# A change to a kernel

A Trainium2 kernel in Tile. Each change is traced through the code before it is run; then its result is given, and at the end why.

## The inputs

From the reference program:

~~~python
kernel_name = 'mk_xattn_seq_d1_seqx_r4_64a91f'
~~~

The reference program's inputs, by name, type and shape:

~~~text
x: float32 [16, 112, 320]
ctx_2048: float32 [16, 375, 512]
fside_S_0: float32 [112]
L0_xattn_W_q: float32 [320, 320]
L0_xattn_W_k: float32 [512, 320]
L0_xattn_W_v: float32 [512, 320]
L0_xattn_W_k_ip: float32 [512, 320]
L0_xattn_W_v_ip: float32 [512, 320]
L0_xattn_W_out: float32 [320, 320]
L0_xattn_b_out: float32 [320]
~~~

## The kernel

This version passes the check below.

~~~python
from contextlib import ExitStack
import concourse.bass as bass
import concourse.tile as tile
from concourse import mybir
from concourse.masks import make_identity
from concourse._compat import with_exitstack
F32 = mybir.dt.float32
F32R = mybir.dt.float32r
BF16 = mybir.dt.bfloat16
AF = mybir.ActivationFunctionType
ALU = mybir.AluOpType
AX = mybir.AxisListType
PSUM = bass.MemoryType.PSUM
S, C, E, H, DH = 112, 320, 512, 20, 16
TT, NI = 371, 4
TP = TT + 1
XW = NI + TP
EK = E // 128
CK = ((0, 128), (1, 128), (2, 64))
T0 = (0, 116, 244)
TN = (116, 128, 127)
TE = (116, 244, 372)
US = 264
UO = DH + NI
UW = 2 * US + UO + TE[2]
MC = 4
LEAD = 10
STEP = 980.0
EPS = 1e-12
DBG = True
@with_exitstack
def xattn_kernel(ctx: ExitStack, tc: tile.TileContext, x, xT, cT, ipT, ipN, fs,
                 wq, wk, wv, wki, wvi, wo, bo, sel, msk, out):
    nc = tc.nc
    NB = x.shape[0]
    NH = NB * H
    NTOK = ipN.shape[0]
    pe, act, dve, pool, sp = nc.tensor, nc.scalar, nc.vector, nc.gpsimd, nc.sync
    ctx.enter_context(tc.manual_schedule())
    cp = ctx.enter_context(tc.tile_pool(name="cp", bufs=1))
    p1 = ctx.enter_context(tc.tile_pool(name="p1", bufs=1))
    p2 = ctx.enter_context(tc.tile_pool(name="p2", bufs=2))
    p3 = ctx.enter_context(tc.tile_pool(name="p3", bufs=3))
    pn_pool = ctx.enter_context(tc.tile_pool(name="pn", bufs=LEAD + 2))
    psS = ctx.enter_context(tc.tile_pool(name="psS", bufs=2, space=PSUM))
    psT = ctx.enter_context(tc.tile_pool(name="psT", bufs=1, space=PSUM))
    psZ = ctx.enter_context(tc.tile_pool(name="psZ", bufs=2, space=PSUM))
    psM = ctx.enter_context(tc.tile_pool(name="psM", bufs=1, space=PSUM))
    psA = ctx.enter_context(tc.tile_pool(name="psA", bufs=2, space=PSUM))
    todo = {}
    now = [0]
    def at(delay, eng, fn):
        todo.setdefault((now[0] + delay, eng), []).append(fn)
    def run(eng):
        for fn in todo.pop((now[0], eng), []):
            fn()
    def run_all():
        while todo:
            for eng in "avp":
                run(eng)
            now[0] += 1
    class Chain:
        LAG = {"vv": 0, "va": 1, "vm": 2, "vp": 1, "av": 1, "am": 2, "aa": 0, "ma": 0, "mv": 0, "mm": 0,
               "pv": 2, "pp": 1, "pm": 1, "ap": 1, "mp": 1, "pa": 1}
        def __init__(self):
            self.ops, self.ready, self.last = [], 0, None
        def add(self, *ops):
            if not self.ops:
                self.last = None
            self.ops.extend(ops)
        def take(self, eng):
            if not self.ops or self.ops[0][0] != eng:
                return None
            if self.last and now[0] < self.last[1] + self.LAG[self.last[0] + eng]:
                return None
            op = self.ops.pop(0)
            op[1]()
            self.last = (eng, now[0])
            return op[2] if len(op) > 2 else 0
        def drain(self):
            while self.ops:
                self.ops.pop(0)[1]()
    mq, gq, dq = Chain(), Chain(), Chain()
    def trickle(n=1):
        for _ in range(n):
            for q in (mq, gq, dq):
                if q.take("v") is not None:
                    break
    def pA():
        return psA.tile([128, 512], F32, tag="A", name="pa")
    def pM():
        return psM.tile([128, 512], F32, tag="M", name="pm")
    def pcopy(dst, src):
        pool.tensor_scalar(dst, src, 1.0, 1.0, ALU.mult, ALU.mult)
    def slot(u):
        return u[:, 0:3 * US].rearrange("p (k w) -> p k w", w=US)[:, :, 0:DH]
    ident = cp.tile([128, 128], F32, name="ident")
    make_identity(nc, ident)
    identb = cp.tile([128, 128], BF16, name="identb")
    dve.tensor_copy(identb, ident)
    half = cp.tile([128, H], F32, name="half")
    dve.memset(half, 0.5)
    KS = [cp.tile([99, H, XW], BF16, name=f"KS{i}") for i in range(2)]
    QS = [cp.tile([99, H * S + 16], BF16, name=f"QS{i}") for i in range(2)]
    QV = [t[:, 0:H * S].rearrange("p (h s) -> p h s", s=S) for t in QS]
    PL = [cp.tile([128, 3, 128], BF16, name=f"PL{i}") for i in range(3)]
    U = [[cp.tile([128, 2, UW], F32R, name=f"U{i}{j}") for j in range(2)] for i in range(2)]
    Ub = [[cp.tile([128, UW], BF16, name=f"Ub{i}{j}") for j in range(2)] for i in range(2)]
    def fill_constants():
        for t in KS:
            pool.memset(t[96:99], 1.0)
        for t in QS:
            dve.memset(t[0:96, H * S:], 0.0)
        for t in PL:
            dve.memset(t[:, :, S:128], 0.0)
        for i in range(2):
            dve.memset(U[i][0][:, :, UO + TE[0]:US].bitcast(F32), 0.0)
            dve.memset(Ub[i][0][:, UO + TE[0]:US], 0.0)
    def load_split(w, nk, nm):
        rows = w.shape[0]
        raw = p2.tile([128, 4, C], F32, tag="V", name="wraw")
        full = rows // 128
        sp.dma_start(raw[:, 0:full, :], w[0:128 * full].rearrange("(k p) c -> p k c", p=128))
        if rows % 128:
            sp.dma_start(raw[0:rows % 128, full, :], w[128 * full:rows])
        hi = cp.tile([128, nk, C], F32R, name=nm + "h")
        lo = cp.tile([128, nk, C], F32R, name=nm + "l")
        for (p, k0, k1) in ((128, 0, full), (rows % 128, full, full + 1)):
            if p and k1 > k0:
                act.copy(hi[0:p, k0:k1], raw[0:p, k0:k1])
                dve.tensor_tensor(lo[0:p, k0:k1], raw[0:p, k0:k1], hi[0:p, k0:k1].bitcast(F32), ALU.subtract)
        return hi, lo
    fst = cp.tile([S, 1], F32, name="fst")
    bob = cp.tile([S, C], F32, name="bob")
    mskt = cp.tile([80, C], F32, name="mskt")
    iph = cp.tile([128, EK, NTOK], F32R, name="iph")
    ipl = cp.tile([128, EK, NTOK], F32R, name="ipl")
    kip = cp.tile([128, 3, 3, NTOK], BF16, name="kip")
    vip = cp.tile([NTOK, C], F32, name="vip")
    def image_tokens():
        ipTt = p1.tile([128, EK, NTOK], F32, tag="ah", name="ipTt")
        sp.dma_start(ipTt, ipT.rearrange("(k p) t -> p k t", p=128))
        ipNt = p1.tile([NTOK, E], F32, tag="qp", name="ipNt")
        sp.dma_start(ipNt, ipN)
        ss = cp.tile([NTOK, 1], F32, name="ss")
        ipj = p1.tile([NTOK, E], F32, tag="xl", name="ipj")
        dve.scalar_tensor_tensor(out=ipj, in0=ipNt, scalar=1.0, in1=ipNt, op0=ALU.mult, op1=ALU.mult, accum_out=ss)
        pool.tensor_tensor(ss, ss, half[0:NTOK, 0:1], ALU.pow)
        dve.tensor_scalar(ss, ss, EPS, None, ALU.max)
        dve.reciprocal(ss, ss)
        dve.tensor_scalar(ipj, ipNt, ss, None, ALU.mult)
        pt = pA()
        for k in range(EK):
            pe.transpose(pt[:, k * NTOK:(k + 1) * NTOK], ipj[:, k * 128:(k + 1) * 128], ident[0:NTOK, 0:NTOK])
        ptv = pt[:, 0:EK * NTOK].rearrange("p (k t) -> p k t", k=EK)
        act.copy(iph, ptv)
        dve.tensor_tensor(ipl, ptv, iph.bitcast(F32), ALU.subtract)
        wraw = p2.tile([128, 4, C], F32, tag="V", name="wraw")
        sp.dma_start(wraw, wki.rearrange("(k p) c -> p k c", p=128))
        for mt, m in CK:
            ps = pA()
            for k in range(EK):
                pe.matmul(ps[0:m, 0:NTOK], wraw[:, k, 128 * mt:128 * mt + m], ipTt[:, k], start=k == 0, stop=k == EK - 1)
            act.copy(kip[0:m, mt, 0], ps[0:m, 0:NTOK])
            r1 = p1.tile([128, NTOK], F32, tag="kr", name="kr")
            dve.tensor_tensor(r1[0:m], ps[0:m, 0:NTOK], kip[0:m, mt, 0], ALU.subtract)
            dve.tensor_copy(kip[0:m, mt, 1], r1[0:m])
            dve.tensor_tensor(kip[0:m, mt, 2], r1[0:m], kip[0:m, mt, 1], ALU.subtract)
        wraw = p2.tile([128, 4, C], F32, tag="V", name="wraw")
        sp.dma_start(wraw, wvi.rearrange("(k p) c -> p k c", p=128))
        ps = pA()
        for k in range(EK):
            pe.matmul(ps[0:NTOK, 0:C], ipTt[:, k], wraw[:, k], start=k == 0, stop=k == EK - 1)
        act.copy(vip, ps[0:NTOK, 0:C])
    V, QP, RAW, XR, XS = {}, {}, {}, {}, {}
    NM, LS, IPS, ZT, QQ, RL, N2 = {}, {}, {}, {}, {}, {}, {}
    PN, PF, PH, SP_, ZP, TPs = {}, {}, {}, {}, {}, {}
    ready = set()
    seen = {"T": -1, "Z": -1, "K": -1, "U": -1, "M": -1}
    def fetch_ctx(b):
        for k in range(EK):
            raw = p1.tile([128, TP], F32, tag="craw", name="craw", bufs=4)
            sp.dma_start(raw, cT[b, 128 * k:128 * k + 128])
            RAW[b, k] = raw
    def fetch_x(g):
        w = min(2, NB - 2 * g) * S
        raw = p1.tile([128, 3, 2 * S], F32, tag="xr", name="xr")
        sp.dma_start(raw[:, 0:2, 0:w], xT[0:256, 2 * g * S:2 * g * S + w].rearrange("(k p) t -> p k t", p=128))
        sp.dma_start(raw[0:64, 2, 0:w], xT[256:320, 2 * g * S:2 * g * S + w])
        XR[g] = raw
    def qsplit(g):
        w = min(2, NB - 2 * g) * S
        raw = XR.pop(g)
        xh = p1.tile([128, 3, 2 * S], F32R, tag="xh", name="xh")
        xl = p1.tile([128, 3, 2 * S], F32R, tag="xl", name="xl")
        XS[g] = xh, xl
        for k0, k1, p in ((0, 2, 128), (2, 3, 64)):
            at(0, "a", lambda k0=k0, k1=k1, p=p: act.copy(xh[0:p, k0:k1, 0:w], raw[0:p, k0:k1, 0:w]))
            at(0, "v", lambda k0=k0, k1=k1, p=p: dve.tensor_tensor(
                xl[0:p, k0:k1, 0:w], raw[0:p, k0:k1, 0:w], xh[0:p, k0:k1, 0:w].bitcast(F32), ALU.subtract))
        at(0, "p", lambda: ready.add(("x", g)))
    def qproj(g):
        w = min(2, NB - 2 * g) * S
        while ("x", g) not in ready:
            yield -1
        xh, xl = XS.pop(g)
        QP[g] = qp = p1.tile([128, 3, 3, 2 * S], BF16, tag="qp", name="qp")
        for mt, m in CK:
            ps = pA()
            n = 0
            for k, p in CK:
                for a, b in ((WQh, xh), (WQl, xh), (WQh, xl)):
                    pe.matmul(ps[0:m, 0:w], a[0:p, k, 128 * mt:128 * mt + m], b[0:p, k, 0:w], start=n == 0, stop=n == 8)
                    n += 1
                    yield 105
            def evac(mt=mt, m=m, ps=ps):
                r1 = p1.tile([128, 2 * S], F32, tag="qr", name="qr", bufs=2)
                q1, q2, q3 = (qp[0:m, mt, j, 0:w] for j in range(3))
                at(0, "a", lambda: act.activation(q1, ps[0:m, 0:w], AF.Copy, scale=0.25))
                at(0, "v", lambda: dve.scalar_tensor_tensor(out=r1[0:m, 0:w], in0=ps[0:m, 0:w], scalar=0.25, in1=q1,
                                                            op0=ALU.mult, op1=ALU.subtract))
                at(1, "a", lambda: act.copy(q2, r1[0:m, 0:w]))
                at(1, "p", lambda: pool.tensor_tensor(q3, r1[0:m, 0:w], q2, ALU.subtract))
            evac()
    def qstack(b):
        qp, c0 = QP[b // 2], (b % 2) * S
        assert seen["T"] >= H * (b - 1) - 1
        for mt, m in CK:
            for r, c in enumerate((0, 0, 1, 1, 0, 2)):
                sp.dma_start(out=QV[b % 2][16 * r:16 * r + 16, 8 * mt:8 * mt + m // 16], in_=qp[0:m, mt, c, c0:c0 + S])
    Xh = [p1.tile([128, XW], F32R, tag=f"Xh{k}", name=f"Xh{k}") for k in range(EK)]
    Xl = [p1.tile([128, XW], F32R, tag=f"Xl{k}", name=f"Xl{k}") for k in range(EK)]
    def split(b, k):
        raw = RAW.pop((b, k))
        e, n = ((pool, "p") if k % 2 else (dve, "v"))
        at(0, "a", lambda: act.copy(Xh[k][:, NI:XW], raw))
        at(0, "a", lambda: act.copy(Xh[k][:, 0:NI], iph[:, k, NI * b:NI * b + NI]))
        at(0, n, lambda: e.tensor_tensor(Xl[k][:, NI:XW], raw, Xh[k][:, NI:XW].bitcast(F32), ALU.subtract))
        at(0, "p", lambda: pcopy(Xl[k][:, 0:NI], ipl[:, k, NI * b:NI * b + NI].bitcast(F32)))
        at(0, "p", lambda: ready.add((b, k)))
        if k == EK - 1 and b + 1 < NB:
            at(2, "p", lambda: fetch_ctx(b + 1))
    def kvg(b):
        if b % 2 == 0:
            qsplit(b // 2)
        if b % 2 == 0:
            yield from qproj(b // 2)
            if 2 * (b // 2 + 1) < NB:
                at(2, "p", lambda: fetch_x(b // 2 + 1))
        for mt, m in CK:
            ps = pA()
            n = 0
            for k in range(EK):
                while (b, k) not in ready:
                    yield -1
                for a, x_ in ((WKh, Xh), (WKl, Xh), (WKh, Xl)):
                    pe.matmul(ps[0:m, 0:TP], a[:, k, 128 * mt:128 * mt + m], x_[k][:, NI:XW], start=n == 0, stop=n == 11)
                    n += 1
                    yield 158
            def evac(mt=mt, m=m, ps=ps):
                kp = p2.tile([128, 3, XW], BF16, tag="kp", name="kp")
                r1 = p1.tile([128, TP], F32, tag="kr1", name="kr1", bufs=2)
                k1, k2, k3 = (kp[0:m, j, NI:XW] for j in range(3))
                def stack(*rows):
                    assert seen["T"] >= H * (b - 1) - 1
                    for r, c in rows:
                        sp.dma_start(out=KS[b % 2][16 * r:16 * r + 16, 8 * mt:8 * mt + m // 16, :], in_=kp[0:m, c, :])
                at(0, "a", lambda: act.copy(k1, ps[0:m, 0:TP]))
                at(0, "v", lambda: dve.tensor_tensor(r1[0:m], ps[0:m, 0:TP], k1, ALU.subtract))
                at(0, "p", lambda: pcopy(kp[0:m, :, 0:NI], kip[0:m, mt, :, NI * b:NI * b + NI]))
                at(0, "p", lambda: stack((0, 0), (2, 0), (5, 0)))
                at(1, "a", lambda: act.copy(k2, r1[0:m]))
                at(1, "p", lambda: pool.tensor_tensor(k3, r1[0:m], k2, ALU.subtract))
                at(1, "p", lambda: stack((1, 1), (3, 1)))
                at(2, "p", lambda: stack((4, 2)))
                if mt == 2:
                    at(2, "p", lambda: (seen.update(K=b), DBG and print("K", b, "at step", now[0])))
                if mt == 0:
                    at(2, "p", lambda: qstack(b))
            while mt == 0 and seen["T"] < H * (b - 1) - 1:
                yield -1
            evac()
        while seen["Z"] < H * (b - 1) - 1:
            yield -1
        V[b] = Vt = p2.tile([128, 3, C], F32, tag="V", name="V")
        u, ub = U[b % 2][0], Ub[b % 2][0]
        for t in range(3):
            c0, w = NI + T0[t], NI + TE[t]
            ps = pA()
            n = 0
            for k in range(EK):
                for a, x_ in ((Xh, Xh), (Xh, Xl), (Xl, Xh)):
                    pe.matmul(ps[:, 0:w], a[k][:, c0:c0 + 128], x_[k][:, 0:w], start=n == 0, stop=n == 11)
                    n += 1
                    yield max(w / 2.4, 107)
            def evac(t=t, c0=c0, w=w, ps=ps):
                s0 = US * t + DH
                hi, lo = u[:, 0, s0:s0 + w], u[:, 1, s0:s0 + w]
                for (d0, d1, sc) in ((0, c0, 1.0), (c0, w, 0.5)):
                    at(0, "a", lambda d0=d0, d1=d1, sc=sc: act.activation(hi[:, d0:d1], ps[:, d0:d1], AF.Copy, scale=sc))
                    at(0, "v", lambda d0=d0, d1=d1, sc=sc: dve.scalar_tensor_tensor(
                        out=lo[:, d0:d1], in0=ps[:, d0:d1], scalar=sc, in1=hi[:, d0:d1].bitcast(F32),
                        op0=ALU.mult, op1=ALU.subtract))
                at(1, "p", lambda: pcopy(ub[:, s0:s0 + w], hi.bitcast(F32)))
            evac()
            ps = pA()
            n = 0
            for k in range(EK):
                for a, x_ in ((Xh, WVh), (Xh, WVl), (Xl, WVh)):
                    pe.matmul(ps[:, 0:C], a[k][:, c0:c0 + 128], x_[:, k], start=n == 0, stop=n == 11)
                    n += 1
                    if t == 2 and n % 3 == 0 and b + 1 < NB:
                        split(b + 1, k)
                    yield 135
            at(0, "a", lambda t=t, ps=ps: act.copy(Vt[:, t], ps[:, 0:C]))
        def last():
            slots_hi(H * b)
            slots_lo(H * b)
            pool.dma_start(out=U[b % 2][1], in_=u)
            sp.dma_start(out=Ub[b % 2][1], in_=ub)
            seen["U"] = b
            if DBG: print("U", b, "at step", now[0])
        at(1, "p", last)
    def scores_mm(i):
        b, h = divmod(i, H)
        SP_[i] = ps = psS.tile([128, 512], F32, tag="S", name="pss")
        pe.matmul(ps[:, 0:NI + TT], QS[b % 2][0:96, h * S:h * S + 128], KS[b % 2][0:96, h, 0:NI + TT],
                  start=True, stop=True)
    def scores_max(i):
        b, h = divmod(i, H)
        if h == 0:
            NM[b] = p3.tile([S, H], F32, tag="nm", name="nm")
            LS[b] = p3.tile([S, H], F32, tag="ls", name="ls")
        dve.tensor_reduce(NM[b][:, h:h + 1], SP_[i][0:S, NI:NI + TT], AX.X, ALU.max, negate=True)
        if h % MC == MC - 1:
            max_rows(i)
    def scores_ip(i):
        b, h = divmod(i, H)
        if h == 0:
            IPS[b] = p3.tile([S, H, NI], F32, tag="ips", name="ips")
        act.copy(IPS[b][:, h], SP_[i][0:S, 0:NI])
    def scores_exp(i):
        b, h = divmod(i, H)
        PN[i] = pn = pn_pool.tile([S, TP], F32, tag="pn", name="pn")
        act.activation(pn[:, 0:TT], SP_.pop(i)[0:S, NI:NI + TT], AF.Exp, bias=NM[b][:, h:h + 1],
                       accum_out=LS[b][:, h:h + 1])
    def max_rows(i):
        b, h = divmod(i, H)
        h0 = h - MC + 1
        nmv = NM[b][:, h0:h + 1]
        m3 = p2.tile([S, 3, MC], BF16, tag="m3", name="m3")
        r = p2.tile([S, MC], F32, tag="mr", name="mr")
        mT = p2.tile([3 * MC, S], BF16, tag="mT", name="mT")
        box = []
        def tr():
            box.append(psM.tile([128, 1024], BF16, tag="M", name="pm"))
            pe.transpose(box[0][0:3 * MC, 0:S], m3.rearrange("p a b -> p (a b)"), identb[0:S, 0:S])
        def ev():
            act.copy(mT, box[0][0:3 * MC, 0:S])
            sp.dma_start(out=QV[b % 2][96:99, h0:h + 1], in_=mT)
            seen["M"] = i
        mq.add(("v", lambda: dve.tensor_copy(m3[:, 0], nmv)),
               ("v", lambda: dve.tensor_tensor(r, nmv, m3[:, 0], ALU.subtract)),
               ("v", lambda: dve.tensor_copy(m3[:, 1], r)),
               ("v", lambda: dve.tensor_tensor(m3[:, 2], r, m3[:, 1], ALU.subtract)),
               ("m", tr, 100), ("a", ev))
    def probs_mm(i):
        b, h = divmod(i, H)
        assert seen["M"] >= i
        seen["T"] = i
        TPs[i] = pt = psT.tile([128, 512], F32, tag="T", name="pt")
        for k in range(3):
            pe.matmul(pt[:, k * S:(k + 1) * S], KS[b % 2][0:99, h, NI + T0[k]:NI + T0[k] + 128],
                      QV[b % 2][0:99, h], start=True, stop=True)
    def probs_exp(i):
        PF[i] = pf = p2.tile([128, 3, S], F32, tag="pf", name="pf")
        act.activation(pf, TPs.pop(i)[:, 0:3 * S].rearrange("p (k s) -> p k s", k=3), AF.Exp)
    def probs_hi(i):
        ph = p2.tile([128, 3, S], F32R, tag="ph", name="ph", bufs=3)
        dve.tensor_copy(ph, PF[i])
        PH[i] = (ph, PL[i % 3])
    def probs_lo(i):
        ph, pl = PH[i]
        pool.tensor_tensor(pl[:, :, 0:S], PF.pop(i), ph.bitcast(F32), ALU.subtract)
    def slots_hi(i):
        b, h = divmod(i, H)
        u, ub = U[b % 2][i % 2], Ub[b % 2][i % 2]
        vs = V[b][:, :, DH * h:DH * h + DH]
        act.copy(slot(u[:, 0]), vs)
        act.copy(slot(ub), vs)
    def slots_lo(i):
        b, h = divmod(i, H)
        u = U[b % 2][i % 2]
        vs = V[b][:, :, DH * h:DH * h + DH]
        pool.tensor_tensor(slot(u[:, 1]), vs, slot(u[:, 0]).bitcast(F32), ALU.subtract)
    PLAN = (("l", 2), ("h0", 2), ("h0", 0), ("l", 1), ("h1", 2), ("h0", 1), ("h1", 1), ("h1", 0), ("l", 0))
    def mix_mm(i):
        b, h = divmod(i, H)
        ph, pl = PH.pop(i)
        seen["Z"] = i
        u, ub = U[b % 2][i % 2], Ub[b % 2][i % 2]
        ZP[i] = z = psZ.tile([128, 512], F32, tag="Z", name="pz")
        for n, (kind, k) in enumerate(PLAN):
            w, kk, c0 = UO + TE[k], TN[k], US * k
            st, sto = n == 0, n == len(PLAN) - 1
            if kind == "l":
                pe.matmul(z[:, 0:w], pl[0:kk, k], ub[0:kk, c0:c0 + w], start=st, stop=sto)
            else:
                pe.matmul(z[0:S, 0:w], ph[0:kk, k], u[0:kk, int(kind[1]), c0:c0 + w], start=st, stop=sto)
    def mix_out(i):
        b, h = divmod(i, H)
        if h == 0:
            QQ[b] = p2.tile([S, H], F32, tag="qq", name="qq")
        z = ZP.pop(i)
        jk = p1.tile([S, TT], BF16, tag="jk", name="jk")
        dve.scalar_tensor_tensor(out=jk, in0=z[0:S, UO:UO + TT], scalar=1.0, in1=PN.pop(i)[:, 0:TT],
                                 op0=ALU.mult, op1=ALU.mult, accum_out=QQ[b][:, h:h + 1])
        if h % 5 == 4:
            norm(b, h - 4)
    def mix_text(i):
        b, h = divmod(i, H)
        if h == 0:
            ZT[b] = p2.tile([S, H, UO], F32, tag="zt", name="zt")
        act.copy(ZT[b][:, h], ZP[i][0:S, 0:UO])
    def norm(b, h0):
        if h0 == 0:
            RL[b] = p2.tile([S, H], F32, tag="rl", name="rl")
            N2[b] = p2.tile([S, H], F32, tag="n2", name="n2")
        hs = slice(h0, h0 + 5)
        rl, n2, ls, qq = RL[b][:, hs], N2[b][:, hs], LS[b][:, hs], QQ[b][:, hs]
        gq.add(("v", lambda: dve.reciprocal(rl, ls)),
               ("v", lambda: dve.scalar_tensor_tensor(out=n2, in0=qq, scalar=2.0, in1=rl, op0=ALU.mult, op1=ALU.mult)),
               ("v", lambda: dve.tensor_tensor(n2, n2, rl, ALU.mult)),
               ("v", lambda: dve.tensor_scalar(n2, n2, 0.0, None, ALU.max)),
               ("p", lambda: pool.tensor_tensor(n2, n2, half[0:S, 0:5], ALU.pow)))
    def finish(b):
        zt, ips, rl, n2 = ZT.pop(b), IPS.pop(b), RL.pop(b), N2.pop(b)
        fu = p2.tile([S, H, NI], F32, tag="fu", name="fu")
        m4 = p2.tile([S, H], F32, tag="m4", name="m4")
        xt = p1.tile([S, C], F32, tag="xt", name="xt")
        at_ = p1.tile([S, H, DH], F32, tag="at", name="at")
        atf = at_.rearrange("p h d -> p (h d)")
        selt = p1.tile([NTOK, 80], F32, tag="selt", name="selt")
        vbd = p1.tile([80, C], F32, tag="vbd", name="vbd")
        pipT = p1.tile([80, S], F32, tag="pipT", name="pipT")
        ah = p1.tile([128, 3, S], F32R, tag="ah", name="ah")
        al = p1.tile([128, 3, S], F32R, tag="al", name="al")
        ps = {}
        def bc(t, n):
            return t.unsqueeze(2).to_broadcast((S, H, n))
        def start():
            sp.dma_start(selt, sel[:, 80 * b:80 * b + 80])
            sp.dma_start(xt, x[b])
            dve.tensor_tensor(at_, zt[:, :, 0:DH], bc(rl, DH), ALU.mult)
        def vmm():
            ps["v"] = pM()
            pe.matmul(ps["v"][0:80, 0:C], selt, vip, start=True, stop=True)
        def tr1():
            ps["t"] = pM()
            pe.transpose(ps["t"][0:80, 0:S], fu.rearrange("p h n -> p (h n)"), ident[0:S, 0:S])
        def imm():
            ps["i"] = pM()
            pe.matmul(ps["i"][0:S, 0:C], pipT, vbd, start=True, stop=True)
        def tr2():
            ps["a"] = pM()
            for k, p in CK:
                pe.transpose(ps["a"][0:p, k * S:(k + 1) * S], atf[:, 128 * k:128 * k + p], ident[0:S, 0:S])
        def src(k0, k1, p):
            return ps["a"][0:p, k0 * S:k1 * S].rearrange("p (k s) -> p k s", s=S)
        def ahi():
            act.copy(ah[:, 0:2], src(0, 2, 128))
            act.copy(ah[0:64, 2:3], src(2, 3, 64))
        def alo(k0, k1, p):
            dve.tensor_tensor(al[0:p, k0:k1], src(k0, k1, p), ah[0:p, k0:k1].bitcast(F32), ALU.subtract)
        def omm():
            ps["o"] = pM()
            n = 0
            for a, w in ((ah, WOh), (ah, WOl), (al, WOh)):
                for k, p in CK:
                    pe.matmul(ps["o"][0:S, 0:C], a[0:p, k], w[0:p, k], start=n == 0, stop=n == 8)
                    n += 1
        def end():
            dve.tensor_tensor(xt, ps["o"][0:S, 0:C], xt, ALU.add)
            sp.dma_start(out[b], xt)
        tt, ts = dve.tensor_tensor, dve.tensor_scalar
        dq.add(
            ("v", start),
            ("p", lambda: pool.tensor_tensor(xt, xt, bob, ALU.add)),
            ("m", vmm, 540),
            ("v", lambda: tt(vbd, ps["v"][0:80, 0:C], mskt, ALU.mult)),
            ("v", lambda: ts(n2, n2, EPS, None, ALU.max)),
            ("v", lambda: dve.reciprocal(n2, n2)),
            ("v", lambda: dve.scalar_tensor_tensor(out=n2, in0=n2, scalar=0.5, in1=rl, op0=ALU.mult, op1=ALU.mult)),
            ("v", lambda: tt(fu, zt[:, :, DH:UO], bc(n2, NI), ALU.mult)),
            ("v", lambda: tt(fu, fu, ips, ALU.add)),
            ("v", lambda: dve.tensor_reduce(m4, fu, AX.X, ALU.max)),
            ("v", lambda: tt(fu, fu, bc(m4, NI), ALU.subtract)),
            ("a", lambda: act.activation(fu, fu, AF.Exp)),
            ("v", lambda: dve.tensor_reduce(m4, fu, AX.X, ALU.add)),
            ("v", lambda: dve.reciprocal(m4, m4)),
            ("v", lambda: ts(m4, m4, fst, None, ALU.mult)),
            ("v", lambda: tt(fu, fu, bc(m4, NI), ALU.mult)),
            ("m", tr1, 110),
            ("a", lambda: act.copy(pipT, ps["t"][0:80, 0:S])),
            ("m", imm, 540),
            ("v", lambda: tt(atf, ps["i"][0:S, 0:C], atf, ALU.add)),
            ("m", tr2, 340),
            ("a", ahi),
            ("v", lambda: alo(0, 2, 128)),
            ("v", lambda: alo(2, 3, 64)),
            ("m", omm, 1200),
            ("v", end),
        )
    fetch_ctx(0)
    WKh, WKl = load_split(wk, 4, "wk")
    fetch_x(0)
    WQh, WQl = load_split(wq, 3, "wq")
    fill_constants()
    sp.dma_start(fst, fs)
    sp.dma_start(bob, bo.to_broadcast((S, C)))
    sp.dma_start(mskt, msk)
    image_tokens()
    WVh, WVl = load_split(wv, 4, "wv")
    WOh, WOl = load_split(wo, 3, "wo")
    for k in range(EK):
        split(0, k)
    run_all()
    for _ in kvg(0):
        run_all()
    run_all()
    def prep_all():
        for b in range(1, NB):
            yield from kvg(b)
    a_gen = prep_all()
    for j in range(min(LEAD, NH)):
        scores_mm(j)
        scores_ip(j)
        scores_max(j)
        scores_exp(j)
        if j >= MC:
            mq.drain()
    for j in range(2):
        probs_mm(j)
        probs_exp(j)
        probs_hi(j)
        probs_lo(j)
    def force(what, b):
        if seen[what] < b:
            print("late", what, b)
            while seen[what] < b:
                if next(a_gen, -1) < 0:
                    for key in sorted(todo, key=lambda k: (k[0], "avp".index(k[1]))):
                        for fn in todo.pop(key):
                            fn()
    credit = 0.0
    base = now[0]
    for i in range(NH + LEAD):
        now[0] = base + i
        if i >= NH and not dq.ops:
            break
        b, h = divmod(i, H)
        if i < NH:
            if h == 0:
                force("U", b)
            credit += STEP
            c = dq.take("m")
            if c is not None:
                credit -= c
            while credit > 0:
                c = next(a_gen, -1)
                if c < 0:
                    credit = min(credit, 0.0)
                    break
                credit -= c
            mix_mm(i)
            if i + 2 < NH:
                probs_mm(i + 2)
            if i + LEAD < NH:
                force("K", (i + LEAD) // H)
                scores_mm(i + LEAD)
            mq.take("m")
        else:
            dq.take("m")
        if 0 < i and i + LEAD - 1 < NH:
            scores_exp(i + LEAD - 1)
        mq.take("a")
        if h + 1 < H and i < NH:
            slots_hi(i + 1)
        run("a")
        if i < NH:
            mix_text(i)
        if i + 2 < NH:
            probs_exp(i + 2)
        if i + LEAD < NH:
            scores_ip(i + LEAD)
        dq.take("a")
        trickle()
        run("v")
        trickle()
        if i < NH:
            mix_out(i)
        trickle()
        if i + 2 < NH:
            probs_hi(i + 2)
        trickle()
        if i + LEAD < NH:
            scores_max(i + LEAD)
        trickle()
        if h + 1 < H and i < NH:
            slots_lo(i + 1)
        if i + 2 < NH:
            probs_lo(i + 2)
        run("p")
        gq.take("p") is None and dq.take("p")
        if i < NH and h == H - 1:
            assert not dq.ops, len(dq.ops)
            gq.drain()
            finish(b)
    dq.drain()
def _layout(inputs):
    import numpy as np
    x = np.asarray(inputs["x"])
    ctx_ = np.asarray(inputs["ctx_2048"])
    NB = x.shape[0]
    g = lambda n: np.asarray(inputs["L0_xattn_" + n])
    text = ctx_[:, 0:TT]
    ip = ctx_[:, TT:].reshape(NB * NI, E)
    cT = np.concatenate([text, text[:, 0:TP - TT]], axis=1).transpose(0, 2, 1)
    perm = []
    for m0, nh in ((0, 8), (8, 8), (16, 4)):
        perm += [(m0 + j) * DH + d for d in range(DH) for j in range(nh)]
    perm = np.array(perm)
    sel = np.zeros((NB * NI, NB * 80), np.float32)
    for b in range(NB):
        for h in range(H):
            for n in range(NI):
                sel[NI * b + n, 80 * b + NI * h + n] = 1.0
    msk = np.zeros((80, C), np.float32)
    for h in range(H):
        msk[NI * h:NI * h + NI, DH * h:DH * h + DH] = 1.0
    arrays = {
        "x": x, "xT": x.reshape(NB * S, C).T, "cT": cT, "ipT": ip.T, "ipN": ip,
        "fs": np.asarray(inputs["fside_S_0"]).reshape(S, 1),
        "wq": g("W_q")[:, perm], "wk": g("W_k")[:, perm], "wv": g("W_v"),
        "wki": g("W_k_ip")[:, perm], "wvi": g("W_v_ip"), "wo": g("W_out"),
        "bo": g("b_out").reshape(1, C), "sel": sel, "msk": msk,
    }
    return {k: np.ascontiguousarray(v) for k, v in arrays.items()}
def kernel(**inputs):
    import concourse.bacc as _bacc
    from concourse.bass_utils import run_bass_kernel_spmd as _run
    nc = _bacc.Bacc("TRN2", target_bir_lowering=False, num_devices=1)
    arrays = _layout(inputs)
    args = [nc.dram_tensor(f"in_{n}", a.shape, mybir.dt.from_np(a.dtype), kind="ExternalInput").ap()
            for n, a in arrays.items()]
    out = nc.dram_tensor("out_0", arrays["x"].shape, F32, kind="ExternalOutput").ap()
    with tile.TileContext(nc) as tc:
        xattn_kernel(tc, *args, out)
    r = _run(nc, [{f"in_{n}": a for n, a in arrays.items()}], core_ids=[0])
    return r.results[0]["out_0"]
~~~

## The check

Each version is built for the chip and then run in the instruction-level simulator with its race detector on. The run must end, and the outputs must be finite and agree with the reference within bounds. A version can fail by a data race, a semaphore race, a deadlock, NaN or inf, wrong values, a read of memory that it has not written, or a refusal by the build. The simulator fills memory that was never written with NaN and refuses most reads of bytes that still belong to an earlier tile. Tile gives a tile its slot at its first write; tiles of one tag take their slots in the order in which the code first writes them, while other ready work may be reordered; a deadlock over slots is found when the kernel is built.

## Change 1, to the kernel above

~~~diff
--- before.py
+++ after.py
@@ -54,10 +54,15 @@
     def run(eng):
         for fn in todo.pop((now[0], eng), []):
             fn()
+    moves = []
+    def restack(n=3):
+        for _ in range(min(n, len(moves))):
+            moves.pop(0)()
     def run_all():
         while todo:
             for eng in "avp":
                 run(eng)
+            restack(99)
             now[0] += 1
     class Chain:
         LAG = {"vv": 0, "va": 1, "vm": 2, "vp": 1, "av": 1, "am": 2, "aa": 0, "ma": 0, "mv": 0, "mm": 0,
@@ -199,6 +204,9 @@
             at(0, "v", lambda k0=k0, k1=k1, p=p: dve.tensor_tensor(
                 xl[0:p, k0:k1, 0:w], raw[0:p, k0:k1, 0:w], xh[0:p, k0:k1, 0:w].bitcast(F32), ALU.subtract))
         at(0, "p", lambda: ready.add(("x", g)))
+    open_ = [0]
+    def close():
+        open_[0] -= 1
     def qproj(g):
         w = min(2, NB - 2 * g) * S
         while ("x", g) not in ready:
@@ -206,6 +214,9 @@
         xh, xl = XS.pop(g)
         QP[g] = qp = p1.tile([128, 3, 3, 2 * S], BF16, tag="qp", name="qp")
         for mt, m in CK:
+            while open_[0] > 1:
+                yield -1
+            open_[0] += 1
             ps = pA()
             n = 0
             for k, p in CK:
@@ -219,6 +230,7 @@
                 at(0, "a", lambda: act.activation(q1, ps[0:m, 0:w], AF.Copy, scale=0.25))
                 at(0, "v", lambda: dve.scalar_tensor_tensor(out=r1[0:m, 0:w], in0=ps[0:m, 0:w], scalar=0.25, in1=q1,
                                                             op0=ALU.mult, op1=ALU.subtract))
+                at(0, "v", close)
                 at(1, "a", lambda: act.copy(q2, r1[0:m, 0:w]))
                 at(1, "p", lambda: pool.tensor_tensor(q3, r1[0:m, 0:w], q2, ALU.subtract))
             evac()
@@ -227,7 +239,8 @@
         assert seen["T"] >= H * (b - 1) - 1
         for mt, m in CK:
             for r, c in enumerate((0, 0, 1, 1, 0, 2)):
-                sp.dma_start(out=QV[b % 2][16 * r:16 * r + 16, 8 * mt:8 * mt + m // 16], in_=qp[0:m, mt, c, c0:c0 + S])
+                moves.append(lambda mt=mt, m=m, r=r, c=c: sp.dma_start(
+                    out=QV[b % 2][16 * r:16 * r + 16, 8 * mt:8 * mt + m // 16], in_=qp[0:m, mt, c, c0:c0 + S]))
     Xh = [p1.tile([128, XW], F32R, tag=f"Xh{k}", name=f"Xh{k}") for k in range(EK)]
     Xl = [p1.tile([128, XW], F32R, tag=f"Xl{k}", name=f"Xl{k}") for k in range(EK)]
     def split(b, k):
@@ -241,13 +254,20 @@
         if k == EK - 1 and b + 1 < NB:
             at(2, "p", lambda: fetch_ctx(b + 1))
     def kvg(b):
-        if b % 2 == 0:
-            qsplit(b // 2)
-        if b % 2 == 0:
-            yield from qproj(b // 2)
-            if 2 * (b // 2 + 1) < NB:
-                at(2, "p", lambda: fetch_x(b // 2 + 1))
+        if b == 0:
+            qsplit(0)
+            yield from qproj(0)
+            at(3, "p", lambda: qstack(0))
+            if NB > 2:
+                at(2, "p", lambda: fetch_x(1))
+        while seen["T"] < H * (b - 1) - 1:
+            yield -1
+        if b > 0:
+            qstack(b)
         for mt, m in CK:
+            while open_[0] > 1:
+                yield -1
+            open_[0] += 1
             ps = pA()
             n = 0
             for k in range(EK):
@@ -264,9 +284,11 @@
                 def stack(*rows):
                     assert seen["T"] >= H * (b - 1) - 1
                     for r, c in rows:
-                        sp.dma_start(out=KS[b % 2][16 * r:16 * r + 16, 8 * mt:8 * mt + m // 16, :], in_=kp[0:m, c, :])
+                        moves.append(lambda r=r, c=c: sp.dma_start(
+                            out=KS[b % 2][16 * r:16 * r + 16, 8 * mt:8 * mt + m // 16, :], in_=kp[0:m, c, :]))
                 at(0, "a", lambda: act.copy(k1, ps[0:m, 0:TP]))
                 at(0, "v", lambda: dve.tensor_tensor(r1[0:m], ps[0:m, 0:TP], k1, ALU.subtract))
+                at(0, "v", close)
                 at(0, "p", lambda: pcopy(kp[0:m, :, 0:NI], kip[0:m, mt, :, NI * b:NI * b + NI]))
                 at(0, "p", lambda: stack((0, 0), (2, 0), (5, 0)))
                 at(1, "a", lambda: act.copy(k2, r1[0:m]))
@@ -274,18 +296,23 @@
                 at(1, "p", lambda: stack((1, 1), (3, 1)))
                 at(2, "p", lambda: stack((4, 2)))
                 if mt == 2:
-                    at(2, "p", lambda: (seen.update(K=b), DBG and print("K", b, "at step", now[0])))
-                if mt == 0:
-                    at(2, "p", lambda: qstack(b))
-            while mt == 0 and seen["T"] < H * (b - 1) - 1:
-                yield -1
+                    at(2, "p", lambda: moves.append(lambda: (seen.update(K=b), DBG and print("K", b, "at step", now[0]))))
             evac()
         while seen["Z"] < H * (b - 1) - 1:
             yield -1
         V[b] = Vt = p2.tile([128, 3, C], F32, tag="V", name="V")
         u, ub = U[b % 2][0], Ub[b % 2][0]
         for t in range(3):
+            if t == 1 and b % 2 and b + 1 < NB:
+                qsplit((b + 1) // 2)
+            if t == 2 and b % 2 and b + 1 < NB:
+                yield from qproj((b + 1) // 2)
+                if b + 3 < NB:
+                    at(2, "p", lambda: fetch_x((b + 3) // 2))
             c0, w = NI + T0[t], NI + TE[t]
+            while open_[0] > 1:
+                yield -1
+            open_[0] += 1
             ps = pA()
             n = 0
             for k in range(EK):
@@ -301,8 +328,12 @@
                     at(0, "v", lambda d0=d0, d1=d1, sc=sc: dve.scalar_tensor_tensor(
                         out=lo[:, d0:d1], in0=ps[:, d0:d1], scalar=sc, in1=hi[:, d0:d1].bitcast(F32),
                         op0=ALU.mult, op1=ALU.subtract))
+                at(0, "v", close)
                 at(1, "p", lambda: pcopy(ub[:, s0:s0 + w], hi.bitcast(F32)))
             evac()
+            while open_[0] > 1:
+                yield -1
+            open_[0] += 1
             ps = pA()
             n = 0
             for k in range(EK):
@@ -313,6 +344,7 @@
                         split(b + 1, k)
                     yield 135
             at(0, "a", lambda t=t, ps=ps: act.copy(Vt[:, t], ps[:, 0:C]))
+            at(0, "a", close)
         def last():
             slots_hi(H * b)
             slots_lo(H * b)
@@ -552,6 +584,7 @@
                     for key in sorted(todo, key=lambda k: (k[0], "avp".index(k[1]))):
                         for fn in todo.pop(key):
                             fn()
+                    restack(99)
     credit = 0.0
     base = now[0]
     for i in range(NH + LEAD):
@@ -581,12 +614,12 @@
             mq.take("m")
         else:
             dq.take("m")
-        if 0 < i and i + LEAD - 1 < NH:
-            scores_exp(i + LEAD - 1)
         mq.take("a")
         if h + 1 < H and i < NH:
             slots_hi(i + 1)
         run("a")
+        if 0 < i and i + LEAD - 1 < NH:
+            scores_exp(i + LEAD - 1)
         if i < NH:
             mix_text(i)
         if i + 2 < NH:
@@ -611,6 +644,7 @@
         if i + 2 < NH:
             probs_lo(i + 2)
         run("p")
+        restack()
         gq.take("p") is None and dq.take("p")
         if i < NH and h == H - 1:
             assert not dq.ops, len(dq.ops)
~~~

### Trace

1. Hunks in order.
- `moves`/`restack`: a FIFO of deferred SP DMAs. `run_all` empties it each round.
- `open_`/`close`: a count of psA tiles in use, tested before each `pA()` in `qproj` and `kvg` (psA, bufs=2).
- `qproj` adds `close` after the DVE evacuation.
- `qstack` and `stack` append to `moves` (QS, KS, `qp`, `kp`).
- `kvg`: `qproj(0)` runs up front. Later groups run in odd b at t==2, with `qsplit` at t==1. The T gate moves to the start.
- The K marker goes through `moves`. V tiles close on "a".
- `force` calls `restack(99)`.
- `scores_exp` moves after `run("a")`; `restack()` follows `run("p")`.

2. Does the psA count balance? Each `open_[0] += 1` meets one `at(0, ..., close)` after its evacuation: three in `qproj`, three for K, six for V. The gate `while open_[0] > 1` admits two tiles, matching bufs=2. A `yield -1` ends the credit loop, and the same step then runs "a" and "v", so `close` runs. In `force` the -1 flushes `todo`; in the prologue `run_all` does. No spin remains.

3. x pipeline. `fetch_x(1)` follows `qproj(0)` when NB>2. b=1 splits XR[1] at t==1 and projects at t==2, then `fetch_x(2)` runs if 4<NB. b=3 pops XR[2] under the same condition 4<NB. Every pop has a fetch, and xr (bufs=1) has been read by the split before the next fetch.

4. `qp` (bufs=1). Is it rewritten while `qstack(b)` still sits in `moves`? For odd b the 18 entries join at the start of `kvg(b)` and leave three per step, so six steps. `qproj` at t==2 comes after 36·158 = 5688 of K work plus 2·2904 of V work, near 11.7 steps at 980. In `force`, the third open tile yields -1 and `restack(99)` empties the list. The old reads are issued first. For b=0, `at(3, "p", ...)` follows q3 at delay 1; for later even b a V tile lies between q3 and the next `kvg`. The bytes are written before they are moved.

5. QS and KS overwrite. Batch b overwrites b-2. The start gate needs `seen["T"] >= H*(b-1)-1`, so all scores and probs matmuls of b-2 are already emitted. Later DMAs get their WAR order from Tile.

6. `kp` (p2, bufs=2): the mt=2 tile takes the mt=0 slot. For b=1, step 0 spends 7 yields, then 6, 6, 6, 7, 6. The mt=0 evacuation is in step 1, mt=1 in step 3, mt=2 in step 5. Restack pops indices 3k..3k+2 in step k; indices 0–17 are `qstack`, and 18–23 are the six mt=0 rows, popped in steps 6 and 7. So `act.copy(k1, ...)` of the third tile is written in code before the six reads of the first. Its slot waits for those DMAs. Does that wait close a cycle?

7. The cycle would need an SP DMA before those rows that depends on work held up by that wait, such as ACT work after k1. The candidate is `sp.dma_start(out=QV...[96:99]...)` behind `act.copy(mT, ...)`. `max_rows` is added at i=1: one v op there, three in step 2, `tr` in step 4 (vm lag 2), `ev` in step 4. The next `ev` is in step 8. SP in steps 5–7 carries only moves, whose sources were emitted earlier: `qp` (step 5) in the prologue, and k1, k2, k3 of mt=0 (steps 6 and 7) in steps 1–2. ACT stalls at k1 while SP can advance, so no cycle forms here.

8. Batch 2 starts at step 18. `finish(0)` ends step 19: `start` in 20, the pool add in 21, `vmm` in 22, costing 540. Credit through step 23 is 6·980−540 = 5340, below 5688, so mt=2 evacuates in step 24. `mq.take("a")` of step 24 precedes `run("a")`, so that mT copy is ahead of k1. The mt=0 rows leave in 24 and 25, and the next mT is in 28. Batch 3 from step 38 repeats this (44; rows 44, 45; mT 44, 48). The margin is one step, and it holds. The `out` and `xt` DMAs do not fall between k1 and those rows.

9. K marker: 36 moves precede it, so it is index 36, popped 12 steps after the start. For b=1 `force("K", 1)` comes at i=10 with 30 entries popped. It prints "late", advances until the psA gate yields -1, flushes `todo` and all moves, and the marker sets K=1. Its own T and Z conditions already hold: at i=20b-10, T is 20b-8 against 20b-21. The FIFO puts every stack DMA before the marker, so `scores_mm` reads KS and QS after their writers in code.

10. `scores_exp(i+9)` now follows `run("a")`. `scores_mm(i+10)` uses the psS slot of i+8, whose exp was emitted a step earlier. `NM` comes from the previous step's `scores_max`. pn holds about 10 live tiles of 12.

11. Legality: no new engine operand or tile size appears; the DMAs are the same SBUF copies from SP. The Trainium skill's DMA page gives no order between two DMAs without a completion wait; Tile's tracking supplies those waits on KS, QS, `qp` and `kp`.

12. The riskiest access is the late `in_=kp[0:m, c, :]` read of mt=0 after the third `kp` tile is written in code. It is closed by SP holding no DMA that depends on work held up by k1's wait between k1 and those rows, as the mT steps 4/8, 24/28 and 44/48 show for ACT. Otherwise the build would report a slot deadlock, which is the main doubt. No value fault was found. The forecast is a pass, with deadlock as the alternative.

Verdict before the run: it passes the check (chance of passing: 60 in 100).

### Result

The version deadlocked.

~~~text
DeadlockException: Deadlock detected!
Tile qr_1298 (needed by I-1328, InstTensorScalarPtr from kernel.py::231) is waiting for a slot of tag 'qr' (without tag= or offset=, a tile's tag is its name) of pool 'p1' (bufs=2); all of that tag's slots are held by qr_1237, qr_1248.
Tile pa_1391 (needed by I-1392, InstMatmult from kernel.py::341) is waiting for a slot of tag 'A' of pool 'psA' (bufs=2); all of that tag's slots are held by pa_1288, pa_1299.
If the tiles on a line above must be live at the same time, raise bufs= for their tag or give some of them another tag.
  line 691, in kernel: with tile.TileContext(nc) as tc:
~~~

## Trying a fix

I-1328 (line 231) is the DVE write of `r1` for mt=2 in `qproj(1)`; qr_1237 and qr_1248 belong to mt=0 and mt=1. Both evacuations fall in step 12, and the new gate lets mt=2 evacuate in step 13. There `run("v")` emits its write before `run("p")` emits `q3`, the last reader of qr_1237. DVE waits for that Pool read; Pool must first do `probs_lo(15)`, which needs `probs_hi(15)`, behind I-1328 on DVE. PE's wait for pa_1391 (line 341) follows, because pa_1288 is read by I-1328. The early `close` with `qr` at two slots set this off. Each `q3` must precede the third `r1` write and that step's `probs_lo`. Emitting it right after `q2` in phase "a" does so without more SBUF or a later `close`.

~~~diff
--- before.py
+++ after.py
@@ -233,5 +233,5 @@
                 at(0, "v", close)
                 at(1, "a", lambda: act.copy(q2, r1[0:m, 0:w]))
-                at(1, "p", lambda: pool.tensor_tensor(q3, r1[0:m, 0:w], q2, ALU.subtract))
+                at(1, "a", lambda: pool.tensor_tensor(q3, r1[0:m, 0:w], q2, ALU.subtract))
             evac()
     def qstack(b):
~~~

In step 13 both readers of qr_1237 are now in code before the write that takes its slot, and the Pool read precedes `probs_lo(15)`. It waits only for `q2` and older work. No tile, count or space changes, and `force` keeps the order. The remaining risk is the deferred reads of `kp` in `moves`, where the third `k1` write precedes reads of the first tile in code, and which later batches could turn into another deadlock. Chance of passing: 73 in 100.

The patched version passed the check.

The pass confirms that emitting `q3` in phase "a" breaks the loop; the patched version was not run on a chip. It cures the fault and keeps the whole change, but puts `q3` ahead of `slots_lo` and `probs_lo` in Pool's order. "Each `q3` must precede" is too strong: one free slot, the `q3` of mt=0, is enough for the third write. A third `qr` slot is another place to mend; it was not run.

## Why change 1 failed

The rule comes from "The check" and the message: a tile takes its slot at its first write, and if every slot is held it waits for the last use of a tile that holds one. That is only a wait, unless the last use is itself held up by that write, here through Pool work that needs later DVE work; then it closes a loop. Before the change `qproj` began on fresh credit, so one `evac()` fell in each step and `q3` of mt=0 came before the write two tiles later.

On a chip. The build stops while the instructions are being ordered, so no program exists and nothing reaches a chip.

The trace in hindsight. Step 2 is where the trace fell short. It balanced `open_` against psA and ended "No spin remains". No step visited `tag="qr", name="qr", bufs=2`, whose tiles live until `q3` at delay 1, while `close` fires at delay 0. Step 6 asked the right question, but only of `kp`, so step 12 named the wrong tag as the main doubt.

The printed code showed it. The old `qproj` ran right after `qsplit`, so `("x", g)` was not ready and `yield -1` started it on a fresh credit. Then 980 against 945 gives 10, 9 and 9 yields, the last of which already belongs to K, and one `evac()` per step barring an intervening debit. The diff splits x at t==1 and projects at t==2, so `qproj` starts on a carried debt. In batch 1, `force("K", 1)` leaves the generator at the mt=0 gate in step 10 with the credit at -41. Step 11 then has 939 for the nine yields of mt=0 and ends at -6, and the 974 of step 12 reach the `evac()` of mt=0 and, after 945, that of mt=1.

Step 4's 11.7 steps are right as a sum and concern `qp` only, but they leave out that `force("K", 1)` in step 10, which step 9 names, runs the last five yields of the t==1 V tile without charging credit, so the matmuls of `qproj` start at the top of step 11.

To carry over. When work paced by a per-step budget moves or gains a gate, recount for every tag its `evac` writes how many tiles can be born before the last read of the oldest. A counter released at delay 0 does not protect a tile read at delay 1.
